# Reordering the first layer's weight-tile loads, their staging slots, and the Pool/Vector share of the low-part splits in the prologue

A Trainium2 kernel in raw Bass, reviewed for correctness before it was run.

## The reference

~~~python
import numpy as np
import jax
import jax.numpy as jnp
def _softmax(x, axis=-1):
    return jax.nn.softmax(x, axis=axis)
def _gelu(x):
    return jax.nn.gelu(x, approximate=True)
def _silu(x):
    return jax.nn.silu(x)
def _sigmoid(x):
    return jax.nn.sigmoid(x)
def _layernorm(x, axis=-1, eps=1e-05):
    m = jnp.mean(x, axis=axis, keepdims=True)
    v = jnp.var(x, axis=axis, keepdims=True)
    return (x - m) / jnp.sqrt(v + eps)
def _scatter_add(tgt, idx, src, axis=0):
    return tgt.at[idx].add(src)
def _segment_sum(src, seg, n):
    return jax.ops.segment_sum(src, seg, n)
kernel_name = 'mk_cond_resid_d2_seqx_r4_8445fe'
def setup_inputs(seed: int=0):
    np.random.seed(seed)
    _w = jnp.asarray
    def _rec_inputs():
        import jax
        import jax.numpy as jnp
        _rk = jax.random.key(seed)
        x = -0.000125 + 0.9999 * jax.random.normal(jax.random.fold_in(_rk, 1), (8, 256, 1024), jnp.float32)
        _lenS = 256 - jax.random.randint(jax.random.fold_in(_rk, 7), (8,), 0, max(1, 256 // 4) + 1, jnp.int32)
        _lenS2 = 256 - jax.random.randint(jax.random.fold_in(_rk, 8), (8,), 0, max(1, 256 // 4) + 1, jnp.int32)
        itok_B_0_23 = jax.random.randint(jax.random.fold_in(_rk, 11), (8,), 0, 24, jnp.int32)
        itok_B_0_7 = jax.random.randint(jax.random.fold_in(_rk, 12), (8,), 0, 8, jnp.int32)
        return (x, itok_B_0_23, itok_B_0_7)
    x, itok_B_0_23, itok_B_0_7 = _rec_inputs()
    def _L0_cond_setup():
        import jax, jax.numpy as jnp
        import numpy as np
        R = 16
        ALPHA = 32
        SCALING = ALPHA / R
        SLOTS = 32
        IN_F = 1024
        OUT_F = 1024
        B, T = (8, 256)
        key = jax.random.key(seed)
        k1, k2, k3, k4, k5, k6 = jax.random.split(key, 6)
        x = jax.random.normal(k1, (B, T, IN_F), dtype=jnp.float32)
        adapter_mapping = jax.random.randint(k2, (B,), 0, SLOTS, dtype=jnp.int32)
        W = jax.random.normal(k3, (OUT_F, IN_F), dtype=jnp.float32) * 0.02
        b = jax.random.normal(k4, (OUT_F,), dtype=jnp.float32) * 0.02
        lora_As = jax.random.normal(k5, (SLOTS, IN_F, R), dtype=jnp.float32) * 0.02
        lora_Bs = jax.random.normal(k6, (SLOTS, R, OUT_F), dtype=jnp.float32) * 0.02
        return {'x': x, 'adapter_mapping': adapter_mapping, 'W': W, 'b': b, 'lora_As': lora_As, 'lora_Bs': lora_Bs}
    _L0_cond_all = _L0_cond_setup()
    _L0_cond_in = {k: v for k, v in _L0_cond_all.items() if k in ('W', 'b', 'lora_As', 'lora_Bs')}
    del _L0_cond_all
    def _L1_cond_setup():
        import jax, jax.numpy as jnp
        import numpy as np
        TOP_K = 2
        LANG_BIAS = 5.0
        SCALING = 32.0 / 16.0
        LANGUAGE_PAD_ID = -1
        key = jax.random.key(seed)
        ks = jax.random.split(key, 6)
        B, T, D, O, E, R = (4, 512, 1024, 1024, 8, 16)
        x = jax.random.normal(ks[0], (B, T, D), dtype=jnp.float32)
        language_ids = jax.random.randint(ks[1], (B,), 0, E).astype(jnp.int64)
        W = jax.random.normal(ks[2], (O, D), dtype=jnp.float32) * (1.0 / np.sqrt(D))
        Wr = jax.random.normal(ks[3], (E, D), dtype=jnp.float32) * (1.0 / np.sqrt(D))
        A = jax.random.normal(ks[4], (E, R, D), dtype=jnp.float32) * (1.0 / np.sqrt(D))
        Bm = jax.random.normal(ks[5], (O, R), dtype=jnp.float32) * 0.0
        Bm = jnp.broadcast_to(Bm, (E, O, R)) + jax.random.normal(ks[5], (E, O, R), dtype=jnp.float32) * 0.02
        return {'x': x, 'language_ids': language_ids, 'W': W, 'Wr': Wr, 'A': A, 'B': Bm}
    _L1_cond_all = _L1_cond_setup()
    _L1_cond_in = {k: v for k, v in _L1_cond_all.items() if k in ('W', 'Wr', 'A', 'B')}
    del _L1_cond_all
    return {'x': x, 'itok_B_0_23': itok_B_0_23, 'itok_B_0_7': itok_B_0_7, 'L0_cond_W': _L0_cond_in['W'], 'L0_cond_b': _L0_cond_in['b'], 'L0_cond_lora_As': _L0_cond_in['lora_As'], 'L0_cond_lora_Bs': _L0_cond_in['lora_Bs'], 'L1_cond_W': _L1_cond_in['W'], 'L1_cond_Wr': _L1_cond_in['Wr'], 'L1_cond_A': _L1_cond_in['A'], 'L1_cond_B': _L1_cond_in['B']}
def reference(x, itok_B_0_23, itok_B_0_7, L0_cond_W, L0_cond_b, L0_cond_lora_As, L0_cond_lora_Bs, L1_cond_W, L1_cond_Wr, L1_cond_A, L1_cond_B):
    import jax
    import jax.numpy as jnp
    def _L0_cond_ref(x, adapter_mapping, W, b, lora_As, lora_Bs):
        import jax, jax.numpy as jnp
        import numpy as np
        R = 16
        ALPHA = 32
        SCALING = ALPHA / R
        SLOTS = 32
        IN_F = 1024
        OUT_F = 1024
        B, T = (8, 256)
        base_out = jnp.einsum('bti,oi->bto', x, W) + b
        A = lora_As[adapter_mapping]
        Bm = lora_Bs[adapter_mapping]
        lora_h = jnp.einsum('bti,bir->btr', x, A)
        lora_out = jnp.einsum('btr,bro->bto', lora_h, Bm)
        return base_out + lora_out * SCALING
    def _L1_cond_ref(x, language_ids, W, Wr, A, B):
        import jax, jax.numpy as jnp
        import numpy as np
        TOP_K = 2
        LANG_BIAS = 5.0
        SCALING = 32.0 / 16.0
        LANGUAGE_PAD_ID = -1
        base = jnp.einsum('btd,od->bto', x, W)
        E = Wr.shape[0]
        logits = jnp.einsum('btd,ed->bte', x.astype(jnp.float32), Wr.astype(jnp.float32))
        expert_targets = language_ids
        valid = expert_targets >= 0
        tgt = jnp.where(valid, expert_targets, 0)
        bias = jax.nn.one_hot(tgt, E, dtype=logits.dtype) * LANG_BIAS
        bias = jnp.where(valid[:, None], bias, 0.0)
        logits = logits + bias[:, None, :]
        topw, topi = jax.lax.top_k(logits, TOP_K)
        weights = jax.nn.softmax(topw, axis=-1)
        gates = jnp.sum(jax.nn.one_hot(topi, E, dtype=weights.dtype) * weights[..., None], axis=-2)
        gates = gates.astype(x.dtype)
        h = jnp.einsum('btd,erd->bter', x, A)
        lora_out = jnp.einsum('bter,bte,eor->bto', h, gates, B)
        return base + SCALING * lora_out
    x = x + _L0_cond_ref(x, itok_B_0_23, L0_cond_W, L0_cond_b, L0_cond_lora_As, L0_cond_lora_Bs)
    x = x + _L1_cond_ref(x, itok_B_0_7, L1_cond_W, L1_cond_Wr, L1_cond_A, L1_cond_B)
    return x
_drawn_inputs = setup_inputs
def setup_inputs(seed=0):
    import zlib
    import numpy as np
    out = dict(_drawn_inputs(seed))
    spreads = {}
    factors = {'L0_cond_b': 4.211, 'L1_cond_Wr': 3.636}
    for name, (base, spread) in spreads.items():
        noise = np.random.default_rng([zlib.crc32(name.encode()), seed]).standard_normal(out[name].shape)
        drawn = base * np.exp(spread * noise) if base else spread * noise
        out[name] = jnp.asarray(drawn.astype(out[name].dtype))
    for name, factor in factors.items():
        out[name] = (out[name] * factor).astype(out[name].dtype)
    return out
~~~

## The kernel before

This version passed the check below.

~~~python
from contextlib import ExitStack
import concourse.bass as bass
from concourse import mybir
F32 = mybir.dt.float32
F32R = mybir.dt.float32r
I32 = mybir.dt.int32
U32 = mybir.dt.uint32
ALU = mybir.AluOpType
ACT = mybir.ActivationFunctionType
P = 128
BANK = 512
LANG_BIAS = 5.0
SCALING = 32.0 / 16.0
def build(nc, x, adapter_ids, language_ids, w0, bias0, lora_a0, lora_b0, w1, w_router, lora_a1, lora_b1, out):
    BATCH, SEQ, D = x.shape
    SLOTS, _, R0 = lora_a0.shape
    E, R1, _ = lora_a1.shape
    O = w0.shape[0]
    TILES = BATCH * SEQ // P
    KT = D // P
    OT = O // P
    PER_BANK = BANK // P
    ER = E * R1
    AR = ER + E
    PIECES = 3
    PIECE = (O + 2 * R0) // PIECES
    PIECE1 = 4 * (-(-(O + AR) // (4 * PIECES)))
    assert SEQ == 2 * P and O == D and ER == P and KT == 2 * PER_BANK and 4 * R0 == 64 and PIECES * PIECE == O + 2 * R0
    assert D == 4 * KT * 32 and PIECE % 32 == 0 and (PIECES - 1) * PIECE1 < O and PIECE1 <= BANK
    x_rows = x.rearrange("b t d -> (b t) d")
    out_rows = out.rearrange("b t d -> (b t) d")
    a1_rows = lora_a1.rearrange("e r d -> (e r) d")
    x1_scratch = nc.dram_tensor("x1_scratch", (P, D), F32, kind="Internal").ap()
    ctx = ExitStack()
    with ctx:
        def sb(name, shape, dt=F32):
            return ctx.enter_context(nc.sbuf_tensor(name, shape, dt))
        def pb(name, shape):
            return ctx.enter_context(nc.psum_tensor(name, shape, F32))
        def sem(name):
            return ctx.enter_context(nc.semaphore(name))
        w0_hi, w0_lo = sb("w0_hi", [P, KT, O + 2 * R0], F32R), sb("w0_lo", [P, KT, O], F32R)
        a0 = w0_hi[:, :, O:O + 2 * R0]
        w1_hi, w1_lo = sb("w1_hi", [P, KT, O + AR], F32R), sb("w1_lo", [P, KT, O + AR], F32R)
        b1_hi, b1_lo = sb("b1_hi", [P, O], F32R), sb("b1_lo", [P, O], F32R)
        a0_raw = sb("a0_raw", [P, KT, R0])
        b0_raw = sb("b0_raw", [P, O])
        b0 = sb("b0", [P, O], F32R)
        x_blocks, x_turned_blocks = sb("x_blocks", [P, D]), sb("x_turned_blocks", [P, D])
        xT_hi, xT_lo = sb("xT_hi", [P, KT, P], F32R), sb("xT_lo", [P, KT, P], F32R)
        x1_turned_rows, x1_turned_blocks = sb("x1_turned_rows", [P, D]), sb("x1_turned_blocks", [P, D])
        x1T_hi, x1T_lo = sb("x1T_hi", [P, KT, P], F32R), sb("x1T_lo", [P, KT, P], F32R)
        outs = sb("outs", [P, 2, O])
        stage = sb("stage", [P, 2, D])
        h_part = sb("h_part", [P, R0])
        h_nat = sb("h_nat", [P, R0])
        h_stack = sb("h_stack", [P, 4, 32])
        hT = sb("hT", [P, P], F32R)
        h1_nat = sb("h1_nat", [P, ER])
        logits = sb("logits", [P, E])
        top = sb("top", [P, 8])
        top_index = sb("top_index", [P, 8], U32)
        top_index_f = sb("top_index_f", [P, 2])
        top_gap = sb("top_gap", [P, 1])
        top_exp = sb("top_exp", [P, 1])
        exp_sum = sb("exp_sum", [P, 1])
        exp_inv = sb("exp_inv", [P, 1])
        top_gate = sb("top_gate", [P, 2])
        gate_each = sb("gate_each", [P, 2, E])
        gates = sb("gates", [P, E])
        gated = sb("gated", [P, ER])
        gT_hi, gT_lo = sb("gT_hi", [P, P], F32R), sb("gT_lo", [P, P], F32R)
        ident = sb("ident", [P, P])
        one = sb("one", [P, 1])
        experts = sb("experts", [P, E])
        languages = sb("languages", [P, BATCH], I32)
        languages_f = sb("languages_f", [P, BATCH])
        language_bias = sb("language_bias", [P, BATCH, E])
        adapters = sb("adapters", [1, BATCH], I32)
        acc0 = pb("acc0", [P, PIECES, BANK])
        h_sum = acc0[:, PIECES - 1, O - (PIECES - 1) * PIECE:PIECE]
        acc1 = pb("acc1", [P, PIECES, BANK])
        ar_sum = acc1[:, PIECES - 1, O - (PIECES - 1) * PIECE1:O - (PIECES - 1) * PIECE1 + AR]
        h_bank = pb("h_bank", [P, BANK])
        g_bank = pb("g_bank", [P, BANK])
        ids_in = sem("ids_in")
        languages_in = sem("languages_in")
        bias_in = sem("bias_in")
        x_in = sem("x_in")
        x1_stored, x1_in = sem("x1_stored"), sem("x1_in")
        a0_in, b0_in = sem("a0_in"), sem("b0_in")
        pair_in = [sem("pair_in_stage"), sem("pair_in_outs")]
        single_in = [sem("single_in_even"), sem("single_in_odd")]
        out_stored = [sem("out_stored_even"), sem("out_stored_odd")]
        ident_made, consts_made, b0_cleared = sem("ident_made"), sem("consts_made"), sem("b0_cleared")
        pool_step, b1_ordered = sem("pool_step"), sem("b1_ordered")
        one_added, w_lo_by_pool = sem("one_added"), sem("w_lo_by_pool")
        a0_split, b0_split, bias_split = sem("a0_split"), sem("b0_split"), sem("bias_split")
        b1_turned = sem("b1_turned")
        x0_used, x1_used = sem("x0_used"), sem("x1_used")
        h_summed, h_turned, y0_summed = sem("h_summed"), sem("h_turned"), sem("y0_summed")
        ar_summed, g_turned, y1_summed = sem("ar_summed"), sem("g_turned"), sem("y1_summed")
        w_hi_done, b1_hi_done = sem("w_hi_done"), sem("b1_hi_done")
        x_hi_done, x1_hi_done = sem("x_hi_done"), sem("x1_hi_done")
        h_part_done, hT_done, b0_hi_done = sem("h_part_done"), sem("hT_done"), sem("b0_hi_done")
        exp_done, g_hi_done, out_done = sem("exp_done"), sem("g_hi_done"), sem("out_done")
        w_turned, x_turned, x1_turned = sem("w_turned"), sem("x_turned"), sem("x1_turned")
        w_lo_by_dve, b1_lo_done = sem("w_lo_by_dve"), sem("b1_lo_done")
        x_lo_done, x1_lo_done = sem("x_lo_done"), sem("x1_lo_done")
        h_stacked, gap_done, gated_done, g_lo_done = sem("h_stacked"), sem("gap_done"), sem("gated_done"), sem("g_lo_done")
        setup_step, h_step, gate_step = sem("setup_step"), sem("h_step"), sem("gate_step")
        loads = ([("w0", t) for t in (6, 7, 4, 5, 2, 3, 0, 1)] + [("a1", 0)] + [("w1", t) for t in range(OT - 2, OT)]
                 + [("router", 0)] + [("w1", t) for t in range(OT - 2)])
        B1_LOAD = len(loads)
        x1_buffers = [x1_turned_rows[:, :], x1_turned_blocks[:, :]]
        def raw_slot(u):
            return (stage if u >= OT or u // 2 % 2 == 0 else outs)[:, u % 2, :]
        def turned_slot(u):
            return x1_buffers[u % 2] if u < OT else outs[:, u % 2, :]
        def wait_raw_free(engine, u):
            if u < OT:
                if u >= 4:
                    engine.wait_ge(w_turned, u - 2)
            else:
                engine.wait_ge(w_turned, OT - 2 if u < OT + 2 else u - 1)
        def wait_raw(engine, u):
            if u < 2:
                engine.wait_ge(single_in[u], 64)
            elif u < OT:
                engine.wait_ge(pair_in[u // 2 % 2], 64 * (u // 4 + (u // 2 % 2)))
            else:
                before = 1 + (u - OT) // 2
                engine.wait_ge(single_in[u % 2], 64 * before + (16 if u == B1_LOAD else 64))
        def wait_turned_free(engine, u):
            if OT <= u < OT + 2:
                engine.wait_ge(w_turned, u - 1)
            elif u >= 2:
                wait_split(engine, u - 1)
        def gets_one(u):
            return loads[u][0] in ("w0", "w1")
        def additions(u):
            return len([v for v in range(u + 1) if gets_one(v)])
        def loaded_through(names):
            return 1 + max(u for u, load in enumerate(loads) if load in names)
        pool_lows = (6, 9, 12, 14, 16)
        def wait_split(engine, count):
            by_pool = len([u for u in range(count) if u in pool_lows])
            if count > by_pool:
                engine.wait_ge(w_lo_by_dve, count - by_pool)
            if by_pool:
                engine.wait_ge(w_lo_by_pool, by_pool)
        H0_AT, H1_AT, X1L_AT = OT - 3, OT + 2, OT + 5
        LATE = (OT + 6,)
        assert H0_AT < OT <= H1_AT < X1L_AT < B1_LOAD
        b1_staged, b1_rows = raw_slot(B1_LOAD), turned_slot(B1_LOAD)
        def in_place(blocks, ks=slice(0, KT)):
            return blocks.rearrange("p (b k j) -> p b k j", b=4, k=KT)[:, :, ks, :]
        def chunks(target, ks=slice(0, KT)):
            return target[:, ks, :].rearrange("p k (b j) -> p b k j", b=4)
        def weight_target(u, w):
            kind, t = loads[u]
            turned = turned_slot(u)
            if kind == "router":
                return w[1][:, :, O + ER:O + AR], turned[:, 0:KT * 32].rearrange("p (k j) -> p k j", k=KT)[:, :, 0:E]
            start = {"w0": t * P, "w1": t * P, "a1": O}[kind]
            return chunks(w[kind != "w0"][:, :, start:start + P]), in_place(turned)
        def b1_target(b1, g):
            return b1[:, :].rearrange("q (p j) -> q j p", j=OT)[:, g * PER_BANK:(g + 1) * PER_BANK, :]
        def b1_bank(g):
            return (h_bank, g_bank)[g][:, :].rearrange("p (k n) -> p k n", k=PER_BANK)
        block = ctx.enter_context(nc.Block())
        @block.sync
        def _(sp):
            def load_blocks(dst, src, arrived):
                for a in range(4):
                    sp.dma_start(dst[32 * a:32 * a + 32, :].rearrange("j (b n) -> j b n", b=4),
                                 src[:, D // 4 * a:D // 4 * (a + 1)].rearrange("(b j) n -> j b n", b=4)
                                 ).then_inc(arrived, 16)
            def load_weights(u):
                wait_raw_free(sp, u)
                slot = raw_slot(u)
                arrived = single_in[u % 2]
                if u == B1_LOAD:
                    sp.dma_start(slot.rearrange("p (e n) -> p e n", e=E),
                                 lora_b1.rearrange("e (p j) r -> p e (j r)", p=P)).then_inc(arrived, 16)
                    return
                kind, t = loads[u]
                if kind == "router":
                    for a in range(4):
                        sp.dma_start(slot[32 * a:32 * a + E, 0:D // 4], w_router[:, D // 4 * a:D // 4 * (a + 1)]
                                     ).then_inc(arrived, 16)
                else:
                    rows = {"w0": w0, "w1": w1, "a1": a1_rows}[kind]
                    load_blocks(slot, rows[t * P:(t + 1) * P, :], arrived)
            def load_pair(u):
                wait_raw_free(sp, u)
                t = loads[u][1]
                pair = (stage, outs)[u // 2 % 2]
                for a in range(4):
                    sp.dma_start(pair[32 * a:32 * a + 32, :, :].rearrange("j s (b n) -> j (s b) n", b=4),
                                 w0[t * P:(t + 2) * P, D // 4 * a:D // 4 * (a + 1)].rearrange(
                                     "(b j) n -> j b n", b=8)).then_inc(pair_in[u // 2 % 2], 16)
            def load_x(i):
                load_blocks(x_blocks[:, :], x_rows[bass.ds(i * P, P), :], x_in)
            def store_x1(i):
                sp.wait_ge(x1_turned, 2 * i + 2)
                sp.dma_start(x1_scratch, x1_turned_rows[:, :]).then_inc(x1_stored, 16)
            def place_x1(i):
                sp.wait_ge(x1_stored, 16 * (i + 1))
                load_blocks(x1_turned_blocks[:, :], x1_scratch, x1_in)
            def slot_id(b):
                return sp.value_load(adapters[0:1, bass.ds(b, 1)], min_val=0, max_val=SLOTS - 1)
            def load_a0(s):
                for a in range(4):
                    sp.dma_start(a0_raw[32 * a:32 * a + 32, :, :],
                                 lora_a0[bass.ds(s, 1), D // 4 * a:D // 4 * (a + 1), :].rearrange(
                                     "s (k c) r -> c (s k) r", k=KT)).then_inc(a0_in, 16)
            def load_b0(s):
                for q in range(4):
                    sp.dma_start(b0_raw[q * R0:(q + 1) * R0, :],
                                 lora_b0[bass.ds(s, 1), :, :].rearrange("s r o -> (s r) o")).then_inc(b0_in, 16)
            def store_out(i, slot):
                sp.wait_ge(out_done, 2 * (i + 1))
                sp.dma_start(out_rows[bass.ds(i * P, P), :], outs[:, slot, :]).then_inc(out_stored[slot], 16)
            sp.dma_start(adapters[0:1, :], adapter_ids.rearrange("(a b) -> a b", a=1)).then_inc(ids_in, 16)
            load_x(0)
            for u in range(2):
                load_weights(u)
            sp.wait_ge(ids_in, 16)
            first_id = slot_id(0)
            load_a0(first_id)
            load_pair(2)
            sp.wait_ge(b0_cleared, 1)
            load_b0(first_id)
            for row in (64, 96):
                sp.dma_start(b0_raw[row:row + 1, :], bias0.rearrange("(a b) -> a b", a=1)).then_inc(bias_in, 16)
            load_pair(4)
            load_pair(6)
            sp.dma_start(languages[:, :], language_ids.rearrange("(a b) -> a b", a=1).to_broadcast([P, BATCH])
                         ).then_inc(languages_in, 16)
            sp.wait_ge(x_turned, 1)
            load_x(1)
            for u in range(OT, OT + 4):
                load_weights(u)
            store_x1(0)
            for u in range(OT + 4, OT + 6):
                load_weights(u)
            wait_split(sp, OT)
            place_x1(0)
            for u in range(OT + 6, B1_LOAD + 1):
                load_weights(u)
            for slot in range(2):
                sp.sem_inc(out_stored[slot], 16)
            with sp.Fori(1, TILES // 2) as n:
                s = slot_id(n)
                sp.wait_ge(a0_split, n)
                load_a0(s)
                sp.wait_ge(b0_split, n)
                load_b0(s)
                for slot in range(2):
                    i = 2 * n + slot
                    sp.wait_ge(x_turned, i)
                    load_x(i)
                    store_x1(i - 1)
                    place_x1(i - 1)
                    store_out(i - 2, slot)
            store_x1(TILES - 1)
            place_x1(TILES - 1)
            for slot in range(2):
                store_out(TILES - 2 + slot, slot)
            for slot in range(2):
                sp.wait_ge(out_stored[slot], 16 * (TILES // 2 + 1))
        @block.gpsimd
        def _(pool):
            steps = [0]
            def link(ins):
                steps[0] += 1
                ins.then_inc(pool_step, 1)
                pool.wait_ge(pool_step, steps[0])
            link(nc.gpsimd.memset(ident[:, :], 0.0))
            nc.gpsimd.affine_select(out=ident[:, :], in_=ident[:, :], compare_op=ALU.not_equal, fill=1.0, base=0,
                                    pattern=[[-1, P]], channel_multiplier=1).then_inc(ident_made, 1)
            pool.wait_ge(ident_made, 1)
            nc.gpsimd.memset(b0_raw[:, :], 0.0).then_inc(b0_cleared, 1)
            pool.wait_ge(b0_cleared, 1)
            link(nc.gpsimd.memset(one[:, :], 1.0))
            link(nc.gpsimd.memset(h_stack[:, :, :], 0.0))
            link(nc.gpsimd.memset(h_stack[:, 2:4, 0:1], 1.0))
            nc.gpsimd.iota(experts[:, :], pattern=[[1, E]], base=0, channel_multiplier=0,
                           allow_small_or_imprecise_dtypes=True).then_inc(consts_made, 1)
            pool.wait_ge(consts_made, 1)
            def split_a0(b, done):
                pool.wait_ge(a0_in, 64 * (b + 1))
                nc.gpsimd.tensor_tensor(out=a0[:, :, 0:R0], in0=a0_raw[:, :, :],
                                        in1=one[:, :].rearrange("p (a b) -> p a b", a=1).to_broadcast([P, KT, R0]),
                                        op=ALU.mult).then_inc(pool_step, 1)
                pool.wait_ge(pool_step, done)
                nc.gpsimd.tensor_tensor(out=a0[:, :, R0:2 * R0], in0=a0_raw[:, :, :],
                                        in1=a0[:, :, 0:R0].bitcast(F32), op=ALU.subtract).then_inc(a0_split, 1)
                pool.wait_ge(a0_split, b + 1)
            def high_b0(b, done):
                pool.wait_ge(b0_in, 64 * (b + 1))
                nc.gpsimd.tensor_tensor(out=b0[0:64, :], in0=b0_raw[0:64, :], in1=one[0:64, :].to_broadcast([64, O]),
                                        op=ALU.mult).then_inc(pool_step, 1)
                pool.wait_ge(pool_step, done)
            def low_b0(b):
                nc.gpsimd.tensor_tensor(out=b0[32:64, :], in0=b0_raw[32:64, :],
                                        in1=b0[32:64, :].bitcast(F32), op=ALU.subtract).then_inc(b0_split, 1)
                pool.wait_ge(b0_split, b + 1)
            def x_low(i):
                for bank in range(2):
                    ks = slice(bank * PER_BANK, (bank + 1) * PER_BANK)
                    pool.wait_ge(x_hi_done, 2 * i + bank + 1)
                    nc.gpsimd.tensor_tensor(out=chunks(xT_lo, ks), in0=in_place(x_turned_blocks[:, :], ks),
                                            in1=chunks(xT_hi, ks).bitcast(F32), op=ALU.subtract).then_inc(x_lo_done, 1)
                    pool.wait_ge(x_lo_done, 2 * i + bank + 1)
            def add_one(u):
                t = loads[u][1]
                wait_raw(pool, u)
                group = slice(32 * (t // 2), 32 * (t // 2) + 32)
                first = raw_slot(u)[group, 128 * (t % 2):128 * (t % 2) + 32]
                diagonal = bass.AP(tensor=first.tensor, offset=first.offset,
                                   ap=[list(first.ap[0]), [D // 4 + 32, 4], [1, 32]])
                ones = ident[group, group].rearrange("p (a n) -> p a n", a=1).to_broadcast([32, 4, 32])
                nc.gpsimd.tensor_tensor(out=diagonal, in0=diagonal, in1=ones, op=ALU.add).then_inc(one_added, 1)
                pool.wait_ge(one_added, additions(u))
            def low_weights(u):
                pool.wait_ge(w_hi_done, u + 1)
                lo, src = weight_target(u, (w0_lo, w1_lo))
                hi, _ = weight_target(u, (w0_hi, w1_hi))
                nc.gpsimd.tensor_tensor(out=lo, in0=src, in1=hi.bitcast(F32), op=ALU.subtract).then_inc(w_lo_by_pool, 1)
                pool.wait_ge(w_lo_by_pool, len([v for v in pool_lows if v <= u]))
            add_one(0)
            add_one(1)
            split_a0(0, steps[0] + 1)
            add_one(2)
            add_one(3)
            add_one(4)
            add_one(5)
            pool.wait_ge(b0_hi_done, 1)
            low_b0(0)
            add_one(6)
            add_one(7)
            low_weights(6)
            nc.gpsimd.tensor_tensor(out=b0[96:128, :], in0=b0_raw[96:128, :],
                                    in1=b0[96:128, :].bitcast(F32), op=ALU.subtract).then_inc(bias_split, 1)
            pool.wait_ge(bias_split, 1)
            for u in range(OT, B1_LOAD):
                if gets_one(u):
                    add_one(u)
                if u - 1 in pool_lows:
                    low_weights(u - 1)
            wait_raw(pool, B1_LOAD)
            wait_turned_free(pool, B1_LOAD)
            nc.gpsimd.tensor_copy(b1_rows.rearrange("p (j e r) -> p e j r", j=OT, e=E),
                                  b1_staged.rearrange("p (e j r) -> p e j r", e=E, j=OT)).then_inc(b1_ordered, 1)
            pool.wait_ge(b1_ordered, 1)
            base = steps[0] + 1
            with pool.Fori(1, TILES // 2) as n:
                pool.wait_ge(h_summed, 2 * n)
                split_a0(n, 2 * n + (base - 1))
                x_low(2 * n)
                pool.wait_ge(y0_summed, PIECES * 2 * n)
                high_b0(n, 2 * n + base)
                low_b0(n)
                x_low(2 * n + 1)
        @block.tensor
        def _(pe):
            def turn_b1():
                pe.wait_ge(b1_ordered, 1)
                for g in range(2):
                    for k in range(PER_BANK):
                        j = g * PER_BANK + k
                        last = nc.tensor.transpose(b1_bank(g)[:, k, :], b1_rows[:, j * P:(j + 1) * P], ident[:, :])
                    last.then_inc(b1_turned, 1)
            def base0(i, piece, end_of_tile=1):
                start = piece * PIECE
                low_end = min(start + PIECE, O)
                last_piece = piece == PIECES - 1
                bank = acc0[:, piece, :]
                for k in range(KT):
                    nc.tensor.matmul(bank[:, 0:PIECE], xT_hi[:, k, :], w0_hi[:, k, start:start + PIECE],
                                     start=(k == 0), stop=False)
                    nc.tensor.matmul(bank[:, 0:low_end - start], xT_hi[:, k, :], w0_lo[:, k, start:low_end],
                                     start=False, stop=False)
                    last = nc.tensor.matmul(bank[:, 0:PIECE], xT_lo[:, k, :], w0_hi[:, k, start:start + PIECE],
                                            start=False, stop=last_piece and k == KT - 1)
                if last_piece:
                    last.then_inc(h_summed, 1)
                if piece == end_of_tile:
                    last.then_inc(x0_used, 1)
            def tile_ready(i, b):
                pe.wait_ge(x_lo_done, 2 * i + 2)
                pe.wait_ge(x1_turned, 2 * i)
                pe.wait_ge(a0_split, b + 1)
            def base1(j, piece):
                last_piece = piece == PIECES - 1
                if last_piece:
                    pe.wait_ge(x1_lo_done, 2 * j + 2)
                    if not (isinstance(j, int) and j == 0):
                        pe.wait_ge(out_done, 2 * j)
                start, end = piece * PIECE1, min((piece + 1) * PIECE1, O + AR)
                for k in range(KT):
                    for x_part, w_part in ((x1T_hi, w1_hi), (x1T_hi, w1_lo), (x1T_lo, w1_hi)):
                        final = k == KT - 1 and x_part is x1T_lo
                        last = nc.tensor.matmul(acc1[:, piece, 0:end - start], x_part[:, k, :],
                                                w_part[:, k, start:end], start=(k == 0 and w_part is w1_hi and x_part is x1T_hi),
                                                stop=last_piece and final)
                if last_piece:
                    last.then_inc(ar_summed, 1)
                if piece == 1:
                    last.then_inc(x1_used, 1)
            def turn_h(i):
                pe.wait_ge(h_stacked, i + 1)
                nc.tensor.transpose(h_bank[:, 0:P], h_stack[:, :, :].rearrange("p a b -> p (a b)"),
                                    ident[:, :]).then_inc(h_turned, 1)
            def lora0(i, b):
                pe.wait_ge(hT_done, i + 1)
                pe.wait_ge(b0_split, b + 1)
                pe.wait_ge(bias_split, 1)
                for piece in (PIECES - 1, 0, 1):
                    start, end = piece * PIECE, min((piece + 1) * PIECE, O)
                    nc.tensor.matmul(acc0[:, piece, 0:end - start], hT[:, :], b0[:, start:end], start=False,
                                     stop=True, skip_group_check=(piece == PIECES - 1)).then_inc(y0_summed, 1)
            def turn_g(j):
                pe.wait_ge(gated_done, j + 1)
                nc.tensor.transpose(g_bank[:, 0:P], gated[:, :], ident[:, :]).then_inc(g_turned, 1)
            def lora1(j):
                pe.wait_ge(g_lo_done, j + 1)
                for piece in (PIECES - 1, 0, 1):
                    start, end = piece * PIECE1, min((piece + 1) * PIECE1, O)
                    for g_part, b_part in ((gT_hi, b1_hi), (gT_hi, b1_lo), (gT_lo, b1_hi)):
                        final = g_part is gT_lo
                        last = nc.tensor.matmul(acc1[:, piece, 0:end - start], g_part[:, :], b_part[:, start:end],
                                                start=False, stop=final, skip_group_check=(piece == PIECES - 1))
                    last.then_inc(y1_summed, 1)
            pe.wait_ge(ident_made, 1)
            pe.wait_ge(x_lo_done, 2)
            pe.wait_ge(a0_split, 1)
            for piece in (2, 1, 0):
                tiles = range(piece * PIECE // P, min((piece + 1) * PIECE - 1, O - 1) // P + 1)
                wait_split(pe, loaded_through([("w0", t) for t in tiles]))
                base0(0, piece, end_of_tile=0)
                if piece == 1:
                    turn_h(0)
            lora0(0, 0)
            tile_ready(1, 0)
            base0(1, 2)
            base0(1, 0)
            turn_h(1)
            base0(1, 1)
            lora0(1, 0)
            for piece in (2, 0, 1):
                tiles = range(piece * PIECE1 // P, min((piece + 1) * PIECE1 - 1, O - 1) // P + 1)
                wait_split(pe, loaded_through([("w1", t) for t in tiles] + [("a1", 0), ("router", 0)]))
                base1(0, piece)
                if piece == 0:
                    turn_b1()
            pe.wait_ge(b1_lo_done, 2)
            turn_g(0)
            with pe.Fori(1, TILES // 2) as n:
                for s in range(2):
                    i = 2 * n + s
                    tile_ready(i, n)
                    base0(i, 2)
                    lora1(i - 2)
                    base0(i, 0)
                    turn_h(i)
                    base0(i, 1)
                    lora0(i, n)
                    base1(i - 1, 2)
                    base1(i - 1, 0)
                    base1(i - 1, 1)
                    turn_g(i - 1)
            lora1(TILES - 2)
            base1(TILES - 1, 2)
            base1(TILES - 1, 0)
            base1(TILES - 1, 1)
            turn_g(TILES - 1)
            lora1(TILES - 1)
        @block.scalar
        def _(act):
            def copy(dst, src, scale=1.0):
                return nc.scalar.activation(dst, src, ACT.Copy, scale=scale)
            def high_weights(lo, hi):
                for u in range(lo, hi):
                    act.wait_ge(w_turned, u + 1)
                    dst, src = weight_target(u, (w0_hi, w1_hi))
                    copy(dst, src).then_inc(w_hi_done, 1)
            def b1_highs():
                for g in range(2):
                    act.wait_ge(b1_turned, g + 1)
                    copy(b1_target(b1_hi, g), b1_bank(g)).then_inc(b1_hi_done, 1)
            def x_highs(i):
                act.wait_ge(x_turned, i + 1)
                if not (isinstance(i, int) and i == 0):
                    act.wait_ge(x0_used, i)
                for bank in range(2):
                    ks = slice(bank * PER_BANK, (bank + 1) * PER_BANK)
                    copy(chunks(xT_hi, ks), in_place(x_turned_blocks[:, :], ks)).then_inc(x_hi_done, 1)
            def x1_highs(i):
                act.wait_ge(x1_in, 64 * (i + 1))
                if not (isinstance(i, int) and i == 0):
                    act.wait_ge(x1_used, i)
                for bank in range(2):
                    ks = slice(bank * PER_BANK, (bank + 1) * PER_BANK)
                    copy(chunks(x1T_hi, ks), in_place(x1_turned_blocks[:, :], ks)).then_inc(x1_hi_done, 1)
            def y_out(j, slot, stores_before):
                act.wait_ge(out_stored[slot], 16 * (stores_before + 1))
                cols = slice((PIECES - 1) * PIECE1, O)
                act.wait_ge(y1_summed, 3 * j + 1)
                copy(outs[:, slot, cols], acc1[:, PIECES - 1, 0:O - (PIECES - 1) * PIECE1]).then_inc(out_done, 1)
                cols = slice(0, 2 * PIECE1)
                act.wait_ge(y1_summed, 3 * j + 3)
                copy(outs[:, slot, cols].rearrange("p (c n) -> p c n", c=2), acc1[:, 0:2, 0:PIECE1]
                     ).then_inc(out_done, 1)
            def h_low_part(i):
                act.wait_ge(h_summed, i + 1)
                copy(h_part[:, :], h_sum[:, R0:2 * R0], scale=SCALING).then_inc(h_part_done, 1)
            def exp_gap(j):
                act.wait_ge(gap_done, j + 1)
                nc.scalar.activation(top_exp[:, :], top_gap[:, :], ACT.Exp).then_inc(exp_done, 1)
            def h_out(i):
                act.wait_ge(h_turned, i + 1)
                copy(hT[:, :], h_bank[:, 0:P]).then_inc(hT_done, 1)
            def g_high(j):
                act.wait_ge(g_turned, j + 1)
                copy(gT_hi[:, :], g_bank[:, 0:P]).then_inc(g_hi_done, 1)
            x_highs(0)
            high_weights(0, 4)
            act.wait_ge(b0_in, 64)
            act.wait_ge(bias_in, 32)
            copy(b0[:, :], b0_raw[:, :]).then_inc(b0_hi_done, 1)
            high_weights(4, H0_AT + 1)
            h_low_part(0)
            high_weights(H0_AT + 1, OT)
            h_out(0)
            high_weights(OT, OT + 1)
            x_highs(1)
            high_weights(OT + 1, H1_AT + 1)
            h_low_part(1)
            high_weights(H1_AT + 1, X1L_AT - 1)
            h_out(1)
            high_weights(X1L_AT - 1, X1L_AT + 1)
            x1_highs(0)
            high_weights(X1L_AT + 1, B1_LOAD)
            b1_highs()
            with act.Fori(1, TILES // 2) as n:
                for s in range(2):
                    i = 2 * n + s
                    x_highs(i)
                    exp_gap(i - 2)
                    g_high(i - 2)
                    h_low_part(i)
                    x1_highs(i - 1)
                    y_out(i - 2, s, n - 1)
                    h_out(i)
            exp_gap(TILES - 2)
            g_high(TILES - 2)
            x1_highs(TILES - 1)
            y_out(TILES - 2, 0, TILES // 2 - 1)
            exp_gap(TILES - 1)
            g_high(TILES - 1)
            y_out(TILES - 1, 1, TILES // 2 - 1)
        @block.vector
        def _(dve):
            def turn_weights(u):
                if gets_one(u):
                    dve.wait_ge(one_added, additions(u))
                else:
                    wait_raw(dve, u)
                wait_turned_free(dve, u)
                size = KT * 32 if loads[u][0] == "router" else D
                nc.vector.transpose(turned_slot(u)[:, 0:size], raw_slot(u)[:, 0:size]
                                    ).then_inc(w_turned, 1)
            def low_weights(u):
                if u in pool_lows:
                    return
                dve.wait_ge(w_hi_done, u + 1)
                lo, src = weight_target(u, (w0_lo, w1_lo))
                hi, _ = weight_target(u, (w0_hi, w1_hi))
                nc.vector.tensor_tensor(out=lo, in0=src, in1=hi.bitcast(F32), op=ALU.subtract).then_inc(w_lo_by_dve, 1)
            def weights(lo, hi):
                for u in range(lo, hi):
                    if u + 1 < B1_LOAD and u + 1 not in LATE:
                        turn_weights(u + 1)
                    low_weights(u)
            def x_lows(i):
                for bank in range(2):
                    ks = slice(bank * PER_BANK, (bank + 1) * PER_BANK)
                    dve.wait_ge(x_hi_done, 2 * i + bank + 1)
                    nc.vector.tensor_tensor(out=chunks(xT_lo, ks), in0=in_place(x_turned_blocks[:, :], ks),
                                            in1=chunks(xT_hi, ks).bitcast(F32), op=ALU.subtract).then_inc(x_lo_done, 1)
            def b1_lows():
                for g in range(2):
                    dve.wait_ge(b1_hi_done, g + 1)
                    nc.vector.tensor_tensor(out=b1_target(b1_lo, g), in0=b1_bank(g),
                                            in1=b1_target(b1_hi, g).bitcast(F32), op=ALU.subtract
                                            ).then_inc(b1_lo_done, 1)
            def x1_lows(i):
                for bank in range(2):
                    ks = slice(bank * PER_BANK, (bank + 1) * PER_BANK)
                    dve.wait_ge(x1_hi_done, 2 * i + bank + 1)
                    nc.vector.tensor_tensor(out=chunks(x1T_lo, ks), in0=in_place(x1_turned_blocks[:, :], ks),
                                            in1=chunks(x1T_hi, ks).bitcast(F32), op=ALU.subtract
                                            ).then_inc(x1_lo_done, 1)
            def stack_h(i):
                dve.wait_ge(h_part_done, i + 1)
                nc.vector.scalar_tensor_tensor(out=h_nat[:, :], in0=h_sum[:, 0:R0], scalar=SCALING,
                                               in1=h_part[:, :], op0=ALU.mult, op1=ALU.add).then_inc(h_step, 1)
                twice = h_nat[:, :].rearrange("p (a r) -> p a r", a=1).to_broadcast([P, 2, R0])
                dve.wait_ge(h_step, 2 * i + 1)
                nc.vector.tensor_copy(h_stack[:, 0:2, 0:R0].bitcast(F32R), twice).then_inc(h_step, 1)
                dve.wait_ge(h_step, 2 * i + 2)
                nc.vector.tensor_tensor(out=h_stack[:, 0:2, R0:2 * R0], in0=twice, in1=h_stack[:, 0:2, 0:R0],
                                        op=ALU.subtract).then_inc(h_stacked, 1)
            def set_language_bias():
                dve.wait_ge(languages_in, 16)
                dve.wait_ge(consts_made, 1)
                nc.vector.tensor_copy(languages_f[:, :], languages[:, :]).then_inc(setup_step, 1)
                dve.wait_ge(setup_step, 1)
                nc.vector.tensor_tensor(
                    out=language_bias[:, :, :],
                    in0=experts[:, :].rearrange("p (a e) -> p a e", a=1).to_broadcast([P, BATCH, E]),
                    in1=languages_f[:, :].rearrange("p (b a) -> p b a", a=1).to_broadcast([P, BATCH, E]),
                    op=ALU.is_equal).then_inc(setup_step, 1)
                dve.wait_ge(setup_step, 2)
                nc.vector.tensor_scalar(language_bias[:, :, :], language_bias[:, :, :], LANG_BIAS, None,
                                        ALU.mult).then_inc(setup_step, 1)
                dve.wait_ge(setup_step, 3)
            GATE_STEPS = 12
            def gate(j, b):
                step = [0]
                def mark(ins):
                    step[0] += 1
                    ins.then_inc(gate_step, 1)
                def link(ins):
                    mark(ins)
                    dve.wait_ge(gate_step, GATE_STEPS * j + step[0])
                dve.wait_ge(ar_summed, j + 1)
                link(nc.vector.tensor_tensor(out=logits[:, :], in0=ar_sum[:, ER:AR],
                                             in1=language_bias[:, bass.ds(b, 1), :].rearrange("p a e -> p (a e)"),
                                             op=ALU.add))
                mark(nc.vector.tensor_copy(h1_nat[:, :], ar_sum[:, 0:ER]))
                link(nc.vector.max(out=top[:, :], in_=logits[:, :]))
                nc.vector.tensor_tensor(out=top_gap[:, :], in0=top[:, 1:2], in1=top[:, 0:1],
                                        op=ALU.subtract).then_inc(gap_done, 1)
                link(nc.vector.max_index(out=top_index[:, :], in_max=top[:, :], in_values=logits[:, :]))
                mark(nc.vector.tensor_copy(top_index_f[:, :], top_index[:, 0:2]))
                dve.wait_ge(exp_done, j + 1)
                link(nc.vector.tensor_scalar(exp_sum[:, :], top_exp[:, :], 1.0, None, ALU.add))
                link(nc.vector.reciprocal(exp_inv[:, :], exp_sum[:, :]))
                mark(nc.vector.tensor_scalar(top_gate[:, 0:1], exp_inv[:, :], SCALING, None, ALU.mult))
                link(nc.vector.scalar_tensor_tensor(out=top_gate[:, 1:2], in0=top_exp[:, :], scalar=SCALING,
                                                    in1=exp_inv[:, :], op0=ALU.mult, op1=ALU.mult))
                mark(nc.vector.tensor_scalar(gate_each[:, 0, :], experts[:, :], top_index_f[:, 0:1],
                                             top_gate[:, 0:1], ALU.is_equal, ALU.mult))
                link(nc.vector.tensor_scalar(gate_each[:, 1, :], experts[:, :], top_index_f[:, 1:2],
                                             top_gate[:, 1:2], ALU.is_equal, ALU.mult))
                link(nc.vector.tensor_tensor(out=gates[:, :], in0=gate_each[:, 0, :], in1=gate_each[:, 1, :],
                                             op=ALU.add))
                assert step[0] == GATE_STEPS
                nc.vector.tensor_tensor(
                    out=gated[:, :].rearrange("p (e r) -> p e r", e=E),
                    in0=h1_nat[:, :].rearrange("p (e r) -> p e r", e=E),
                    in1=gates[:, :].rearrange("p (e a) -> p e a", a=1).to_broadcast([P, E, R1]),
                    op=ALU.mult).then_inc(gated_done, 1)
            def turn_x(i):
                dve.wait_ge(x_in, 64 * (i + 1))
                if not (isinstance(i, int) and i == 0):
                    dve.wait_ge(x_lo_done, 2 * i)
                nc.vector.transpose(x_turned_blocks[:, :], x_blocks[:, :]).then_inc(x_turned, 1)
            def turn_x1(i):
                if not (isinstance(i, int) and i == 0):
                    dve.wait_ge(x1_stored, 16 * i)
                cols = slice((PIECES - 1) * PIECE, O)
                dve.wait_ge(y0_summed, 3 * i + 1)
                nc.vector.transpose(x1_turned_rows[:, cols], acc0[:, PIECES - 1, 0:O - (PIECES - 1) * PIECE]
                                    ).then_inc(x1_turned, 1)
                cols = slice(0, 2 * PIECE)
                dve.wait_ge(y0_summed, 3 * i + 3)
                nc.vector.transpose(x1_turned_rows[:, cols].rearrange("p (c n) -> p c n", c=2),
                                    acc0[:, 0:2, 0:PIECE]).then_inc(x1_turned, 1)
            def g_low(j):
                dve.wait_ge(g_hi_done, j + 1)
                nc.vector.tensor_tensor(out=gT_lo[:, :], in0=g_bank[:, 0:P], in1=gT_hi[:, :].bitcast(F32),
                                        op=ALU.subtract).then_inc(g_lo_done, 1)
            turn_x(0)
            turn_weights(0)
            x_lows(0)
            weights(0, H0_AT + 1)
            dve.wait_ge(consts_made, 1)
            stack_h(0)
            weights(H0_AT + 1, OT)
            turn_x(1)
            weights(OT, OT + 1)
            x_lows(1)
            turn_x1(0)
            weights(OT + 1, H1_AT + 1)
            stack_h(1)
            weights(H1_AT + 1, X1L_AT + 1)
            x1_lows(0)
            turn_weights(X1L_AT + 1)
            weights(X1L_AT + 1, B1_LOAD)
            set_language_bias()
            b1_lows()
            with dve.Fori(1, TILES // 2) as n:
                for s in range(2):
                    i = 2 * n + s
                    turn_x(i)
                    turn_x1(i - 1)
                    gate(i - 2, n - 1)
                    g_low(i - 2)
                    stack_h(i)
                    x1_lows(i - 1)
            turn_x1(TILES - 1)
            gate(TILES - 2, BATCH - 1)
            g_low(TILES - 2)
            x1_lows(TILES - 1)
            gate(TILES - 1, BATCH - 1)
            g_low(TILES - 1)
_INS = ["x", "itok_B_0_23", "itok_B_0_7", "L0_cond_W", "L0_cond_b", "L0_cond_lora_As", "L0_cond_lora_Bs",
        "L1_cond_W", "L1_cond_Wr", "L1_cond_A", "L1_cond_B"]
def kernel(**inputs):
    import numpy as _np
    import concourse.bacc as _bacc
    from concourse import mybir as _mybir
    from concourse.bass_utils import run_bass_kernel_spmd as _run
    nc = _bacc.Bacc("TRN2", target_bir_lowering=False, num_devices=1)
    arrays, args = {}, []
    for name in _INS:
        a = _np.ascontiguousarray(inputs[name])
        arrays[f"in_{name}"] = a
        args.append(nc.dram_tensor(f"in_{name}", a.shape, _mybir.dt.from_np(a.dtype), kind="ExternalInput").ap())
    shape = inputs["x"].shape
    args.append(nc.dram_tensor("out_y", shape, _mybir.dt.float32, kind="ExternalOutput").ap())
    build(nc, *args)
    r = _run(nc, [arrays], core_ids=[0])
    return r.results[0]["out_y"]
~~~

## The change

The prologue should reach the first matmuls sooner. Within each loaded pair of W0 tiles the higher tile is now processed first, so piece 2 (tiles 5, 6, 7) is complete after three loads instead of four. The pair DMA still brings two adjacent tiles in ascending order, so `raw_slot` swaps the slot index and `load_pair` takes its base from `loads[u + 1]`. The first pair load is issued ahead of the LoRA A load, and Pool takes over the low split of load 3 to relieve the Vector engine.

~~~diff
--- before.py
+++ after.py
@@ -108,14 +108,16 @@
         w_lo_by_dve, b1_lo_done = sem("w_lo_by_dve"), sem("b1_lo_done")
         x_lo_done, x1_lo_done = sem("x_lo_done"), sem("x1_lo_done")
         h_stacked, gap_done, gated_done, g_lo_done = sem("h_stacked"), sem("gap_done"), sem("gated_done"), sem("g_lo_done")
         setup_step, h_step, gate_step = sem("setup_step"), sem("h_step"), sem("gate_step")
-        loads = ([("w0", t) for t in (6, 7, 4, 5, 2, 3, 0, 1)] + [("a1", 0)] + [("w1", t) for t in range(OT - 2, OT)]
+        loads = ([("w0", t) for t in (6, 7, 5, 4, 3, 2, 1, 0)] + [("a1", 0)] + [("w1", t) for t in range(OT - 2, OT)]
                  + [("router", 0)] + [("w1", t) for t in range(OT - 2)])
         B1_LOAD = len(loads)
         x1_buffers = [x1_turned_rows[:, :], x1_turned_blocks[:, :]]
         def raw_slot(u):
-            return (stage if u >= OT or u // 2 % 2 == 0 else outs)[:, u % 2, :]
+            if 2 <= u < OT:
+                return (stage, outs)[u // 2 % 2][:, 1 - u % 2, :]
+            return stage[:, u % 2, :]
         def turned_slot(u):
             return x1_buffers[u % 2] if u < OT else outs[:, u % 2, :]
         def wait_raw_free(engine, u):
             if u < OT:
@@ -141,9 +143,9 @@
         def additions(u):
             return len([v for v in range(u + 1) if gets_one(v)])
         def loaded_through(names):
             return 1 + max(u for u, load in enumerate(loads) if load in names)
-        pool_lows = (6, 9, 12, 14, 16)
+        pool_lows = (3, 6, 9, 12, 14, 16)
         def wait_split(engine, count):
             by_pool = len([u for u in range(count) if u in pool_lows])
             if count > by_pool:
                 engine.wait_ge(w_lo_by_dve, count - by_pool)
@@ -193,9 +195,9 @@
                     rows = {"w0": w0, "w1": w1, "a1": a1_rows}[kind]
                     load_blocks(slot, rows[t * P:(t + 1) * P, :], arrived)
             def load_pair(u):
                 wait_raw_free(sp, u)
-                t = loads[u][1]
+                t = loads[u + 1][1]
                 pair = (stage, outs)[u // 2 % 2]
                 for a in range(4):
                     sp.dma_start(pair[32 * a:32 * a + 32, :, :].rearrange("j s (b n) -> j (s b) n", b=4),
                                  w0[t * P:(t + 2) * P, D // 4 * a:D // 4 * (a + 1)].rearrange(
@@ -227,10 +229,10 @@
             for u in range(2):
                 load_weights(u)
             sp.wait_ge(ids_in, 16)
             first_id = slot_id(0)
+            load_pair(2)
             load_a0(first_id)
-            load_pair(2)
             sp.wait_ge(b0_cleared, 1)
             load_b0(first_id)
             for row in (64, 96):
                 sp.dma_start(b0_raw[row:row + 1, :], bias0.rearrange("(a b) -> a b", a=1)).then_inc(bias_in, 16)
@@ -331,11 +333,12 @@
                 nc.gpsimd.tensor_tensor(out=lo, in0=src, in1=hi.bitcast(F32), op=ALU.subtract).then_inc(w_lo_by_pool, 1)
                 pool.wait_ge(w_lo_by_pool, len([v for v in pool_lows if v <= u]))
             add_one(0)
             add_one(1)
-            split_a0(0, steps[0] + 1)
             add_one(2)
             add_one(3)
+            split_a0(0, steps[0] + 1)
+            low_weights(3)
             add_one(4)
             add_one(5)
             pool.wait_ge(b0_hi_done, 1)
             low_b0(0)
~~~

## The check

The check is the build for the chip, then a run in the instruction-level simulator with its race detector on. The run must end, and the outputs must be finite and agree with the reference within bounds. The ways it can end:

A. it passes
B. a data race: two accesses to the same memory (SBUF, PSUM or DRAM) that nothing orders, a PSUM bank conflict among them
C. a semaphore race: a wait that different increments can meet, or an increment or clear that is not ordered with a wait and can change what the wait sees
D. deadlock or hang: instructions wait on each other for ever, whether the build finds the cycle, the simulator stops, or the run times out
E. NaN or inf turns up in an output or on the way
F. wrong values: finite, but they differ from the reference by more than the check allows
G. a read of memory that was never written or still holds another tile's data, or an access out of bounds
H. the build refuses the kernel: no space, an operand or instruction that the hardware rules do not allow, or a check of the builder such as low-precision accumulation
I. the chip stops the program with an error

## The review, before the run

Constants: OT = 8, KT = 8, PIECE = 352, PIECE1 = 388, B1_LOAD = 18. W0 loads u = 0..7 now carry tiles 6, 7, 5, 4, 3, 2, 1, 0.

**Slot against tile.** `load_pair(2)` uses `loads[3]`, tile 4, so outs[0] = tile 4 and outs[1] = tile 5. `raw_slot(2)` (tile 5) is outs[1] and `raw_slot(3)` (tile 4) is outs[0]. Pairs 4 and 6 work the same way. `add_one` takes t from `loads[u]`, and its group, column offset and stride of 288 still hit the diagonal. Values are safe.

**Raw slot reuse by DMA.** `load_pair(4)` waits for w_turned 2 and `load_pair(6)` for 4; each covers both slots of the earlier pair. Loads 8 and 9 reuse stage[0] (last u = 5) and stage[1] (last u = 4) after w_turned 6. Safe.

**Turned slot reuse for u < 8.** Turn 5 waits on `wait_split(4)`: three DVE lows (0, 1, 2) and one Pool low (3). Turns 6 and 7 need DVE counts 4 and 5 with Pool count 1. Each low follows its high, so ACT's read is covered too. Safe.

**Turned slots for u = 8 and 9.** This is the place to distrust most. `turned_slot(u)` moves to `outs[:, u % 2, :]`, and the unchanged guard is `engine.wait_ge(w_turned, u - 1)`.
- Before, outs[0] was the raw slot of u = 6 and outs[1] that of u = 7. Waits of 7 and 8 covered exactly those reads.
- Now `(stage, outs)[u // 2 % 2][:, 1 - u % 2, :]` puts u = 7 in outs[0] and u = 6 in outs[1].
- Turn 8 therefore writes outs[0] after w_turned >= 7, which proves turn 6 complete. The reader of outs[0] is turn 7, which raises w_turned to 8.

Other orderings do not close the gap. The DVE order in `weights(H0_AT + 1, OT)` is turn 7, then low 6 (returns at once, Pool owns it), then turn 8. Turn 8's `wait_raw` needs single_in[0] >= 128. SP issued that load after w_turned 6, which says nothing of turn 7. Load 8 is `a1`, so there is no `one_added` wait. Only DVE program order separates the two accesses.

The kernel does not rely on that order elsewhere. The `OT <= u < OT + 2` branch is reached only by DVE and guards only DVE's own earlier read. Turn 10 waits on low 8, and `turn_x(1)` on `x_lows(0)`. The Trainium skill's VectorE page says the gap between consecutive DVE instructions is not a data-visibility fence. What it measures is read-after-write, so a detector that accepts same-engine write-after-read would let this through. Simulated values would probably still be right.

**Pool order and deadlock.** `low_weights(3)` waits for w_hi_done 4, which needs turn 3, which needs one_added 4; `add_one(3)` now precedes it. ACT does highs 0..3 before waiting on b0. `split_a0` needs only a0_in, which SP issues without waiting on Pool. Turn 4 waits for `add_one(4)`, which follows `low_weights(3)`; no cycle. `pool_step` numbering is unchanged.

**Counts.** The Pool low waits become 1..6 for loads 3, 6, 9, 12, 14, 16. PE piece 2 waits for `wait_split(3)`, piece 1 for 6, and piece 0 for 8 (six DVE, two Pool). `place_x1(0)` uses `wait_split(sp, OT)`, which now includes Pool low 3's read of x1_turned_blocks. pair_in targets of 64, 64 and 128 match four DMAs per pair.

**Loops, numerics, PSUM.** Steady-state loops, banks, start flags and dtypes are unchanged. The low split is the same fp32 subtraction on either engine.

Chances: A 27%, B 64%, C 2%, D 3%, E 0%, F 2%, G 1%, H 1%, I 0%.
Forecast: B

## The result

The version failed with a data race.

~~~text
RaceCondition: Single-core race (core 0)
WRITE(outs) without proper synchronization with prior op READ(outs) which is DVE instruction #19, but this WRITE is only synchronized with DVE instructions through #17.
Prior Instruction I-1434 : DVE StreamTranspose wait:S[w_lo_by_pool]>=1 out=[dt.float32@x1_turned_blocks_set:[[1024, 128], [1, 1024]]] in=[dt.float32@outs_set:[[2048, 128], [1, 1024]]]  update:S[w_turned]++1
Current Instruction I-1437 : DVE StreamTranspose wait:S[w_turned]>=7 out=[dt.float32@outs_set:[[2048, 128], [1, 1024]]] in=[dt.float32@stage_set:[[2048, 128], [1, 1024]]]  update:S[w_turned]++1
~~~

## The repair

A later version passed the same check. Against the failing version:

~~~diff
--- before.py
+++ after.py
@@ -135,7 +135,7 @@
                 engine.wait_ge(single_in[u % 2], 64 * before + (16 if u == B1_LOAD else 64))
         def wait_turned_free(engine, u):
             if OT <= u < OT + 2:
-                engine.wait_ge(w_turned, u - 1)
+                engine.wait_ge(w_turned, OT)
             elif u >= 2:
                 wait_split(engine, u - 1)
         def gets_one(u):
~~~

## Why

**The fault.** Two consecutive Vector transposes use the same half of `outs`, and the wait between them covers one transpose too few. The changed line is `return (stage, outs)[u // 2 % 2][:, 1 - u % 2, :]`. The line it leaves out of step is the unchanged guard `engine.wait_ge(w_turned, u - 1)` in `wait_turned_free`.

`w_turned` is raised only by `turn_weights`, in order of u. A value of 7 therefore proves that the transposes of loads 0 to 6 are done.

- Before the change, load 6 was staged in `outs[:, 0, :]` and load 7 in `outs[:, 1, :]`. The turned slot of load 8 is `outs[:, 8 % 2, :]`, half 0, so its wait for 7 covered the read of load 6. Load 9 writes half 1, and its wait for 8 covered the read of load 7.
- After the change, `1 - u % 2` puts load 7 in half 0 and load 6 in half 1. Load 8 still writes half 0 after a wait for 7. The reader it must follow is now load 7's transpose, which raises the count to 8.
- Load 9 writes half 1, last read by load 6, and waits for 8. That is one more than it needs, so it is safe.

**The message.** The prior instruction reads `outs`, writes `x1_turned_blocks` and waits on `S[w_lo_by_pool]>=1`. That fits only load 7. Its turned slot is `x1_buffers[1]`, and `wait_split` over six loads counts one Pool low, load 3. Load 5 carries the same Pool wait but reads `stage`. Load 3 reads `outs` but has no Pool wait. The current instruction writes `outs`, reads `stage` and waits on `S[w_turned]>=7`, so it is load 8.

Counting the Vector engine's compute instructions from one gives the tool's numbers:

- `turn_x(0)` is 1, turn 0 is 2, and `x_lows(0)` is 3 and 4.
- Turn 1 to low 2 are 5 to 10, turn 4 is 11 and turn 5 is 12.
- Low 4 is 13, turn 6 is 14 and low 5 is 15.
- The three instructions of `stack_h(0)` are 16 to 18.
- Turn 7 is 19 and turn 8 is 20.

The wait for 7 reaches instruction 14. The furthest earlier wait on this engine is `dve.wait_ge(h_step, 2 * i + 2)` in `stack_h`, which reaches instruction 17. This agrees with "only synchronized with DVE instructions through #17". No wait that load 8's transpose depends on reaches 19; program order alone puts 19 first, and the detector does not accept that.

**The repair.** It is the single line `engine.wait_ge(w_turned, OT)`. Load 8 now waits for 8, which includes turn 7. Load 9 waits for 8 as it did before. Turn 7 precedes turn 8 in the Vector program, so the wait can always be met. The repair cures the fault: the write is held until the last reader of either half of `outs` has finished. It also no longer depends on which half holds which load.

**What has nothing to do with it.** The Pool low for load 3, the `split_a0` move and the earlier `load_pair(2)` did not cause the race, and the passing version keeps them. The new load order and the `loads[u + 1]` base are also kept. The order is why the slots were swapped; both are consistent with the data.

**Not settled.** The runs do not show whether the failing version would have computed right values, because the detector stopped it.

## On a chip

Nothing shown settles whether a chip would go wrong. The Trainium skill's VectorE page says the gap between consecutive Vector instructions is not a data-visibility fence, but the stale data it measured was read-after-write, whereas here a later write follows an earlier read on the same in-order engine. Harm looks unlikely but is not excluded.

## The review in hindsight

The review was right in letter and in place. The deciding step was to rework the unchanged guard against the new slot map: "Turn 8 therefore writes outs[0] after w_turned >= 7, which proves turn 6 complete." It then looked for other orderings through `wait_raw`, the SP issue order and `one_added`, and found only program order left.

It hesitated over whether a detector would accept same-engine write-after-read, which fits the 27% on A. The code gave a hint, which the review used: the `OT <= u < OT + 2` branch is reached only by DVE and guards only DVE's own earlier read, and it sat in a version that had passed.

One small gap is that its list of other orderings left out the `h_step` waits of `stack_h(0)`, which lie between turn 6 and turn 7. They extend the proven prefix to instruction 17, still short of 19, so the conclusion stands.

## What to carry to other kernels

When a change permutes which buffer half holds which item, recompute every wait whose count was derived from the old mapping, including guards that the diff does not touch. For each reuse, name the last reader of that exact half and check that the awaited count proves that reader complete. In this run the race detector did not take program order on the Vector engine as ordering, even for a write that follows a read. Where several slots are released together, waiting for the last reader of all of them does not depend on the mapping.
